# Reduction shares of the first batch tile, an optional two-step Pool fold, and the schedule of the second tile's table gathers

A Trainium2 kernel in raw Bass, reviewed for correctness before it was run.

## The reference

~~~python
import numpy as np
import jax
import jax.numpy as jnp
def _softmax(x, axis=-1):
    return jax.nn.softmax(x, axis=axis)
def _gelu(x):
    return jax.nn.gelu(x, approximate=True)
def _silu(x):
    return jax.nn.silu(x)
def _sigmoid(x):
    return jax.nn.sigmoid(x)
def _layernorm(x, axis=-1, eps=1e-05):
    m = jnp.mean(x, axis=axis, keepdims=True)
    v = jnp.var(x, axis=axis, keepdims=True)
    return (x - m) / jnp.sqrt(v + eps)
def _scatter_add(tgt, idx, src, axis=0):
    return tgt.at[idx].add(src)
def _segment_sum(src, seg, n):
    return jax.ops.segment_sum(src, seg, n)
kernel_name = 'mk_dlrm_tower_d1_rec_r8_437481'
def setup_inputs(seed: int=0):
    np.random.seed(seed)
    _w = jnp.asarray
    def _rec_inputs():
        import jax
        import jax.numpy as jnp
        _tk = jax.random.key(seed)
        dense_ctx = jax.random.normal(jax.random.fold_in(_tk, 190), (512, 16), jnp.float32)
        ids = jnp.stack([jax.random.randint(jax.random.fold_in(_tk, 200 + f), (512,), 0, v, jnp.int32) for f, v in enumerate([125000, 12500, 12500, 12500, 1000, 1250, 1250, 1000, 1250, 12500, 1000, 1000, 1000, 125000, 12500, 125000, 1000, 1250, 1000, 12500, 1000, 1000, 1250, 1000, 1250, 1250, 12500, 1250, 1000, 1250, 12500, 1000])], axis=1)
        tbl_0 = 0.05 * jax.random.normal(jax.random.fold_in(_tk, 500 + 0), (125000, 64), jnp.float32)
        tbl_1 = 0.05 * jax.random.normal(jax.random.fold_in(_tk, 500 + 1), (12500, 64), jnp.float32)
        tbl_2 = 0.05 * jax.random.normal(jax.random.fold_in(_tk, 500 + 2), (12500, 64), jnp.float32)
        tbl_3 = 0.05 * jax.random.normal(jax.random.fold_in(_tk, 500 + 3), (12500, 64), jnp.float32)
        tbl_4 = 0.05 * jax.random.normal(jax.random.fold_in(_tk, 500 + 4), (1000, 64), jnp.float32)
        tbl_5 = 0.05 * jax.random.normal(jax.random.fold_in(_tk, 500 + 5), (1250, 64), jnp.float32)
        tbl_6 = 0.05 * jax.random.normal(jax.random.fold_in(_tk, 500 + 6), (1250, 64), jnp.float32)
        tbl_7 = 0.05 * jax.random.normal(jax.random.fold_in(_tk, 500 + 7), (1000, 64), jnp.float32)
        tbl_8 = 0.05 * jax.random.normal(jax.random.fold_in(_tk, 500 + 8), (1250, 64), jnp.float32)
        tbl_9 = 0.05 * jax.random.normal(jax.random.fold_in(_tk, 500 + 9), (12500, 64), jnp.float32)
        tbl_10 = 0.05 * jax.random.normal(jax.random.fold_in(_tk, 500 + 10), (1000, 64), jnp.float32)
        tbl_11 = 0.05 * jax.random.normal(jax.random.fold_in(_tk, 500 + 11), (1000, 64), jnp.float32)
        tbl_12 = 0.05 * jax.random.normal(jax.random.fold_in(_tk, 500 + 12), (1000, 64), jnp.float32)
        tbl_13 = 0.05 * jax.random.normal(jax.random.fold_in(_tk, 500 + 13), (125000, 64), jnp.float32)
        tbl_14 = 0.05 * jax.random.normal(jax.random.fold_in(_tk, 500 + 14), (12500, 64), jnp.float32)
        tbl_15 = 0.05 * jax.random.normal(jax.random.fold_in(_tk, 500 + 15), (125000, 64), jnp.float32)
        tbl_16 = 0.05 * jax.random.normal(jax.random.fold_in(_tk, 500 + 16), (1000, 64), jnp.float32)
        tbl_17 = 0.05 * jax.random.normal(jax.random.fold_in(_tk, 500 + 17), (1250, 64), jnp.float32)
        tbl_18 = 0.05 * jax.random.normal(jax.random.fold_in(_tk, 500 + 18), (1000, 64), jnp.float32)
        tbl_19 = 0.05 * jax.random.normal(jax.random.fold_in(_tk, 500 + 19), (12500, 64), jnp.float32)
        tbl_20 = 0.05 * jax.random.normal(jax.random.fold_in(_tk, 500 + 20), (1000, 64), jnp.float32)
        tbl_21 = 0.05 * jax.random.normal(jax.random.fold_in(_tk, 500 + 21), (1000, 64), jnp.float32)
        tbl_22 = 0.05 * jax.random.normal(jax.random.fold_in(_tk, 500 + 22), (1250, 64), jnp.float32)
        tbl_23 = 0.05 * jax.random.normal(jax.random.fold_in(_tk, 500 + 23), (1000, 64), jnp.float32)
        tbl_24 = 0.05 * jax.random.normal(jax.random.fold_in(_tk, 500 + 24), (1250, 64), jnp.float32)
        tbl_25 = 0.05 * jax.random.normal(jax.random.fold_in(_tk, 500 + 25), (1250, 64), jnp.float32)
        tbl_26 = 0.05 * jax.random.normal(jax.random.fold_in(_tk, 500 + 26), (12500, 64), jnp.float32)
        tbl_27 = 0.05 * jax.random.normal(jax.random.fold_in(_tk, 500 + 27), (1250, 64), jnp.float32)
        tbl_28 = 0.05 * jax.random.normal(jax.random.fold_in(_tk, 500 + 28), (1000, 64), jnp.float32)
        tbl_29 = 0.05 * jax.random.normal(jax.random.fold_in(_tk, 500 + 29), (1250, 64), jnp.float32)
        tbl_30 = 0.05 * jax.random.normal(jax.random.fold_in(_tk, 500 + 30), (12500, 64), jnp.float32)
        tbl_31 = 0.05 * jax.random.normal(jax.random.fold_in(_tk, 500 + 31), (1000, 64), jnp.float32)
        _rk = jax.random.fold_in(_tk, 7)
        W_top1 = 0.0441942 * jax.random.normal(jax.random.fold_in(_tk, 801), (512, 512), jnp.float32)
        W_top2 = 0.0441942 * jax.random.normal(jax.random.fold_in(_tk, 802), (512, 256), jnp.float32)
        W_top3 = 0.0625 * jax.random.normal(jax.random.fold_in(_tk, 803), (256, 1), jnp.float32)
        b_top1 = jnp.zeros((512,), jnp.float32)
        b_top2 = jnp.zeros((256,), jnp.float32)
        return (dense_ctx, ids, tbl_0, tbl_1, tbl_2, tbl_3, tbl_4, tbl_5, tbl_6, tbl_7, tbl_8, tbl_9, tbl_10, tbl_11, tbl_12, tbl_13, tbl_14, tbl_15, tbl_16, tbl_17, tbl_18, tbl_19, tbl_20, tbl_21, tbl_22, tbl_23, tbl_24, tbl_25, tbl_26, tbl_27, tbl_28, tbl_29, tbl_30, tbl_31, W_top1, b_top1, W_top2, b_top2, W_top3)
    dense_ctx, ids, tbl_0, tbl_1, tbl_2, tbl_3, tbl_4, tbl_5, tbl_6, tbl_7, tbl_8, tbl_9, tbl_10, tbl_11, tbl_12, tbl_13, tbl_14, tbl_15, tbl_16, tbl_17, tbl_18, tbl_19, tbl_20, tbl_21, tbl_22, tbl_23, tbl_24, tbl_25, tbl_26, tbl_27, tbl_28, tbl_29, tbl_30, tbl_31, W_top1, b_top1, W_top2, b_top2, W_top3 = _rec_inputs()
    def _L0_rec_setup():
        import jax, jax.numpy as jnp
        import numpy as np
        FIELDS = 32
        EMBED = 64
        PAIRS = FIELDS * (FIELDS - 1) // 2
        BATCH = 256
        key = jax.random.key(seed)
        k1, k2 = jax.random.split(key)
        x = jax.random.normal(k1, (BATCH, FIELDS, EMBED), dtype=jnp.float32)
        kernel = jax.random.normal(k2, (EMBED, PAIRS, EMBED), dtype=jnp.float32) * 0.05
        return {'x': x, 'kernel': kernel}
    _L0_rec_all = _L0_rec_setup()
    _L0_rec_in = {k: v for k, v in _L0_rec_all.items() if k in ('kernel',)}
    del _L0_rec_all
    return {'dense_ctx': dense_ctx, 'ids': ids, 'tbl_0': tbl_0, 'tbl_1': tbl_1, 'tbl_2': tbl_2, 'tbl_3': tbl_3, 'tbl_4': tbl_4, 'tbl_5': tbl_5, 'tbl_6': tbl_6, 'tbl_7': tbl_7, 'tbl_8': tbl_8, 'tbl_9': tbl_9, 'tbl_10': tbl_10, 'tbl_11': tbl_11, 'tbl_12': tbl_12, 'tbl_13': tbl_13, 'tbl_14': tbl_14, 'tbl_15': tbl_15, 'tbl_16': tbl_16, 'tbl_17': tbl_17, 'tbl_18': tbl_18, 'tbl_19': tbl_19, 'tbl_20': tbl_20, 'tbl_21': tbl_21, 'tbl_22': tbl_22, 'tbl_23': tbl_23, 'tbl_24': tbl_24, 'tbl_25': tbl_25, 'tbl_26': tbl_26, 'tbl_27': tbl_27, 'tbl_28': tbl_28, 'tbl_29': tbl_29, 'tbl_30': tbl_30, 'tbl_31': tbl_31, 'W_top1': W_top1, 'b_top1': b_top1, 'W_top2': W_top2, 'b_top2': b_top2, 'W_top3': W_top3, 'L0_rec_kernel': _L0_rec_in['kernel']}
def reference(dense_ctx, ids, tbl_0, tbl_1, tbl_2, tbl_3, tbl_4, tbl_5, tbl_6, tbl_7, tbl_8, tbl_9, tbl_10, tbl_11, tbl_12, tbl_13, tbl_14, tbl_15, tbl_16, tbl_17, tbl_18, tbl_19, tbl_20, tbl_21, tbl_22, tbl_23, tbl_24, tbl_25, tbl_26, tbl_27, tbl_28, tbl_29, tbl_30, tbl_31, W_top1, b_top1, W_top2, b_top2, W_top3, L0_rec_kernel):
    import jax
    import jax.numpy as jnp
    def _L0_rec_ref(x, kernel):
        import jax, jax.numpy as jnp
        import numpy as np
        FIELDS = 32
        EMBED = 64
        PAIRS = FIELDS * (FIELDS - 1) // 2
        BATCH = 256
        iu, ju = jnp.triu_indices(FIELDS, k=1)
        p = x[:, iu, :]
        q = x[:, ju, :]
        result = jnp.einsum('bpe,fpe,bpf->bp', p, kernel, q)
        return result
    e = jnp.stack([tbl_0[ids[:, 0]], tbl_1[ids[:, 1]], tbl_2[ids[:, 2]], tbl_3[ids[:, 3]], tbl_4[ids[:, 4]], tbl_5[ids[:, 5]], tbl_6[ids[:, 6]], tbl_7[ids[:, 7]], tbl_8[ids[:, 8]], tbl_9[ids[:, 9]], tbl_10[ids[:, 10]], tbl_11[ids[:, 11]], tbl_12[ids[:, 12]], tbl_13[ids[:, 13]], tbl_14[ids[:, 14]], tbl_15[ids[:, 15]], tbl_16[ids[:, 16]], tbl_17[ids[:, 17]], tbl_18[ids[:, 18]], tbl_19[ids[:, 19]], tbl_20[ids[:, 20]], tbl_21[ids[:, 21]], tbl_22[ids[:, 22]], tbl_23[ids[:, 23]], tbl_24[ids[:, 24]], tbl_25[ids[:, 25]], tbl_26[ids[:, 26]], tbl_27[ids[:, 27]], tbl_28[ids[:, 28]], tbl_29[ids[:, 29]], tbl_30[ids[:, 30]], tbl_31[ids[:, 31]]], axis=1)
    z = _L0_rec_ref(e, L0_rec_kernel)
    z = z.reshape(z.shape[0], -1)
    h = jnp.concatenate([z, dense_ctx], axis=1)
    h = jnp.maximum(h @ W_top1 + b_top1, 0.0)
    h = jnp.maximum(h @ W_top2 + b_top2, 0.0)
    y = h @ W_top3
    return y
_drawn_inputs = setup_inputs
def setup_inputs(seed=0):
    import zlib
    import numpy as np
    out = dict(_drawn_inputs(seed))
    spreads = {'b_top1': (0.0, 0.1), 'b_top2': (0.0, 0.1)}
    factors = {'tbl_0': 6.658,
     'tbl_1': 6.055,
     'tbl_2': 5.746,
     'tbl_3': 5.832,
     'tbl_4': 4.95,
     'tbl_5': 6.513,
     'tbl_6': 5.69,
     'tbl_7': 5.001,
     'tbl_8': 5.216,
     'tbl_9': 5.757,
     'tbl_10': 5.578,
     'tbl_11': 5.78,
     'tbl_12': 5.437,
     'tbl_13': 5.076,
     'tbl_14': 6.158,
     'tbl_15': 5.742,
     'tbl_16': 5.375,
     'tbl_17': 5.756,
     'tbl_18': 4.929,
     'tbl_19': 5.691,
     'tbl_20': 5.404,
     'tbl_21': 5.953,
     'tbl_22': 5.928,
     'tbl_23': 5.596,
     'tbl_24': 6.173,
     'tbl_25': 5.558,
     'tbl_26': 5.836,
     'tbl_27': 5.573,
     'tbl_28': 6.15,
     'tbl_29': 5.679,
     'tbl_30': 5.709,
     'tbl_31': 6.16}
    for name, (base, spread) in spreads.items():
        noise = np.random.default_rng([zlib.crc32(name.encode()), seed]).standard_normal(out[name].shape)
        drawn = base * np.exp(spread * noise) if base else spread * noise
        out[name] = jnp.asarray(drawn.astype(out[name].dtype))
    for name, factor in factors.items():
        out[name] = (out[name] * factor).astype(out[name].dtype)
    return out
~~~

## The kernel before

This version passed the check below.

~~~python
from contextlib import ExitStack
import numpy as np
import concourse.bass as bass
from concourse import mybir
from concourse.alu_op_type import AluOpType as ALU
F32 = mybir.dt.float32
F32R = mybir.dt.float32r
I32 = mybir.dt.int32
ACT = mybir.ActivationFunctionType
AX_X = mybir.AxisListType.X
P = 128
FIELDS = 32
E = 64
PAIRS = FIELDS * (FIELDS - 1) // 2
UNIT = 16
QUAD = 4
SLOTS = 16
V_SLOTS = 3
P_SLOTS = 4
MORE_SLOTS = 3
PARTS = 8
K_SLOTS = 4
K_AHEAD = 3
def plan():
    def unit(side, ks, js):
        pairs = [(2 * side * k + i, 2 * side * k + side + j) for k in ks for j in js for i in range(side)]
        return dict(side=side, ks=list(ks), js=list(js), pairs=pairs)
    sq4 = [unit(4, [k], range(4)) for k in range(4)]
    sq8 = [[unit(8, [k], (2 * q, 2 * q + 1)) for q in range(4)] for k in range(2)]
    sq2 = [unit(2, range(4 * h, 4 * h + 4), range(2)) for h in range(2)]
    sq1 = [unit(1, range(8 * h, 8 * h + 8), range(1)) for h in range(2)]
    sq16 = [unit(16, [0], [j]) for j in range(16)]
    order = ([sq4[1], sq8[0][2], sq8[0][3], sq2[0], sq1[0], sq4[0], sq8[0][0], sq8[0][1]]
             + sq16[12:] + sq16[8:12] + [sq4[3], sq4[2], sq2[1], sq1[1]]
             + [sq8[1][2], sq8[1][3], sq8[1][0], sq8[1][1]] + sq16[4:8] + sq16[:4])
    full = [u for u in order if len(u["pairs"]) == UNIT]
    groups = [full[n:n + 2] for n in range(0, len(full), 2)]
    groups.insert(2, sq1)
    at = 0
    for g, group in enumerate(groups):
        for u in group:
            u["at"], u["group"] = at, g
            at += len(u["pairs"])
    assert at == PAIRS
    return order, groups
ORDER, GROUPS = plan()
UNITS = len(ORDER)
STORED = [pair for group in GROUPS for u in group for pair in u["pairs"]]
TRIU = {(i, j): i * (2 * FIELDS - i - 1) // 2 + j - i - 1 for i in range(FIELDS) for j in range(i + 1, FIELDS)}
STORED_TO_TRIU = np.array([TRIU[pair] for pair in STORED])
FIRST_USE = {q: min(n for n, u in enumerate(ORDER) if any(j // QUAD == q for _, j in u["pairs"])) for q in range(8)}
LAST_USE = {q: max(n for n, u in enumerate(ORDER) if any(j // QUAD == q for _, j in u["pairs"])) for q in range(8)}
QUADS = sorted(range(8), key=lambda q: (FIRST_USE[q], q))
GATHER_UNITS = 28
GATHER_GROUPS = (1, 0, 3, 2)
QUAD_AT = {3: -6, 2: -4, 1: -2, 0: 0, 7: 5, 6: 8, 5: 11, 4: 14}
PIECE_AT = [15, 15, 16, 16, 21, 22, 23, 24, 25, 26, 27]
def quad_schedule(tiles):
    at = {}
    for t in range(tiles):
        for q, n in QUAD_AT.items():
            c = t * UNITS + n if t or n > 0 else max(0, n + 4) // 2
            assert c <= t * UNITS + FIRST_USE[q] - (3 if t else 0)
            if q >= 4 or t:
                assert c > (t if q >= 4 else t - 1) * UNITS + LAST_USE[(q + 4) % 8]
            at.setdefault(c, []).append((t, q))
    return at
FIRST_TILE = "PDPD.DPDPDPDPDPDPDP.DPDPDPADPADA".replace(".", "D")
OTHER_TILES = "PGAP.GAPGAPGAPGAGDG.AGDAPGAPGAPG".replace(".", "D")
LAST_TILE = OTHER_TILES[:-4] + "GPDD"
def shares(tiles):
    name = dict(P="pe", D="dve", G="pool", A="act")
    rows = [FIRST_TILE] + [OTHER_TILES] * (tiles - 2) + [LAST_TILE]
    assert all(len(row) == UNITS for row in rows)
    return [name[a] for row in rows for a in row]
LAG = {"dve": 1, "pe": 3, "pool": 4}
ACT_PAIRS = 6
def interaction_tower(nc, ids, dense, tables, k_raw, w1, b1, w2, b2, w3, y):
    tiles = dense.shape[0] // P
    zd = PAIRS + dense.shape[1]
    h1_dim, h2_dim = w1.shape[-1], w2.shape[-1]
    c0, c1, c2 = zd // P, h1_dim // P, h2_dim // P
    how = shares(tiles)
    def nth(kind, count):
        return how[:count + 1].count(kind)
    def tile_end(kind, t):
        return nth(kind, (t + 1) * UNITS - 1)
    pieces = [("turn", c) for c in range(c0)] + [("one", n) for n in range(c1)] + [("two", n) for n in range(c2)]
    pieces += [("three", 0)]
    ONE, TWO, THREE = c0, c0 + c1, c0 + c1 + c2
    quads_before = quad_schedule(tiles)
    quads = [tq for c in sorted(quads_before) for tq in quads_before[c]]
    pieces_after = {}
    for t in range(1, tiles):
        for i, n in enumerate(PIECE_AT):
            pieces_after.setdefault(t * UNITS + n, []).append((t - 1, i))
    with ExitStack() as ctx:
        def sb(name, shape, dt=F32):
            return ctx.enter_context(nc.sbuf_tensor(name, shape, dt))
        def psum(name, shape):
            return ctx.enter_context(nc.psum_tensor(name, shape, F32))
        def sem(name):
            return ctx.enter_context(nc.semaphore(name))
        kk = sb("kk", [P, PAIRS * E], F32R)
        emb = [sb(f"emb{i}", [P, FIELDS, E]) for i in range(2)]
        twice = sb("twice", [P, QUAD, 2, E])
        xh = sb("xh", [P, SLOTS, P], F32R)
        xl = sb("xl", [P, SLOTS, P], F32R)
        prod = sb("prod", [P, P_SLOTS, UNIT * E])
        room = sb("room", [P, K_SLOTS, UNIT * E])
        k_high = sb("k_high", [P, 2, UNIT * E])
        z = [sb(f"z{i}", [P, zd]) for i in range(2)]
        zT = sb("zT", [P, c0, P])
        h1T = sb("h1T", [P, c1, P])
        h2T = zT[:, 0:c2, :]
        y_sb = sb("y_sb", [1, P])
        idx = sb("idx", [P, tiles * FIELDS], I32)
        ident = sb("ident", [P, P])
        b1_sb = sb("b1_sb", [P, c1])
        b2_sb = sb("b2_sb", [P, c2])
        w3_sb = sb("w3_sb", [P, c2])
        flat_room = room[:, :, :].rearrange("p a b -> p (a b)")
        w1_sb = flat_room[:, 0:c0 * h1_dim].rearrange("p (c n) -> p c n", c=c0)
        w2_sb = flat_room[:, c0 * h1_dim:c0 * h1_dim + c1 * h2_dim].rearrange("p (c n) -> p c n", c=c1)
        v = [psum(f"v{i}", [P, UNIT * E]) for i in range(V_SLOTS)]
        pT = psum("pT", [P, QUAD, P])
        partial = psum("partial", [P, 4 * P])
        ids_in = sem("ids_in")
        ident_zero, ident_ready = sem("ident_zero"), sem("ident_ready")
        gathered = [[sem(f"gathered{h}_{g}") for g in range(4)] for h in range(2)]
        k_in = [sem(f"k_in{i}") for i in range(K_SLOTS)]
        k_rounded = sem("k_rounded")
        k_high_placed = sem("k_high_placed")
        k_low = sem("k_low")
        k_moved = [sem(f"k_moved{i}") for i in range(K_SLOTS)]
        small_in = sem("small_in")
        w_in = sem("w_in")
        dense_in = [sem(f"dense_in{i}") for i in range(2)]
        quad_doubled, quad_transposed = sem("quad_doubled"), sem("quad_transposed")
        quad_high, quad_low = sem("quad_high"), sem("quad_low")
        v_ready = sem("v_ready")
        products = sem("products")
        partly = dict(pe=sem("partly_pe"), pool=sem("partly_pool"))
        summed = {kind: sem(f"summed_{kind}") for kind in ("dve", "pe", "pool", "act")}
        piece_made, piece_taken = sem("piece_made"), sem("piece_taken")
        y_out = sem("y_out")
        def group_cols(g):
            return sum(len(u["pairs"]) for u in GROUPS[g]) * E // 2
        def placed(g, half, side):
            n = len(GROUPS[g][0]["pairs"]) * E
            at = GROUPS[g][0]["at"] * E
            both = kk[64 * side:64 * side + 64, at:at + 2 * n].rearrange("p (u h c) -> p u h c", u=2, h=2)
            return both[:, :, half, :]
        def packed(buf, g, half):
            return buf[64 * half:64 * half + 64, 0:group_cols(g)].rearrange("p (u c) -> p u c", u=2)
        def ring(t):
            return [prod[:, i, :] for i in range(P_SLOTS)] + (
                [k_high[:, 0, :], k_high[:, 1, :], room[:, K_SLOTS - 1, :]] if t >= 1 else [])
        slot_of, last_in = [], []
        taken = {}
        for c in range(tiles * UNITS):
            n = len(ring(c // UNITS))
            slot_of.append(c % n)
            last_in.append(taken.get(c % n))
            taken[c % n] = c
        def products_of(c):
            return ring(c // UNITS)[slot_of[c]]
        def wait_slot(eng, c):
            b = last_in[c]
            if b is not None:
                done = partly["pe"] if how[b] == "pe" else summed[how[b]]
                eng.wait_ge(done, nth(how[b], b))
        def wait_z(eng, t):
            for kind in ("dve", "pe", "pool", "act"):
                if tile_end(kind, t):
                    eng.wait_ge(summed[kind], tile_end(kind, t))
        def piece_out(t, i):
            return pT[:, 0, :] if t < tiles - 1 else v[i % V_SLOTS][:, 0:P]
        def wait_z_free(eng, t):
            if t >= 2:
                eng.wait_ge(piece_made, (t - 2) * len(pieces) + c0)
        block = ctx.enter_context(nc.Block())
        @block.sync
        def _(sp):
            sp.dma_start(idx[:, :], ids).then_inc(ids_in, 16)
            def load_k(g):
                cols = group_cols(g)
                at = GROUPS[g][0]["at"] * E // 2
                sp.dma_start(room[:, g % K_SLOTS, 0:cols], k_raw[:, at:at + cols]).then_inc(k_in[g % K_SLOTS], 16)
            def load_dense(t):
                sp.dma_start(z[t % 2][:, PAIRS:zd], dense[t * P:(t + 1) * P, :]).then_inc(dense_in[t % 2], 16)
            for g in range(K_SLOTS):
                load_k(g)
            for g in range(len(GROUPS)):
                sp.wait_ge(k_low, g + 1)
                for half in range(2):
                    sp.dma_start(placed(g, half, 1 - half).bitcast(F32), packed(room[:, g % K_SLOTS, :], g, half)
                                 ).then_inc(k_moved[g % K_SLOTS], 16)
                if g >= 1 and g - 1 + K_SLOTS < len(GROUPS):
                    sp.wait_ge(k_moved[(g - 1) % K_SLOTS], 32 * ((g - 1) // K_SLOTS + 1))
                    load_k(g - 1 + K_SLOTS)
            for t in range(2):
                load_dense(t)
            for s in range(K_SLOTS):
                sp.wait_ge(k_moved[s], 32 * len(range(s, len(GROUPS), K_SLOTS)))
            sp.dma_start(b1_sb[:, :], b1).then_inc(small_in, 16)
            sp.dma_start(b2_sb[:, :], b2).then_inc(small_in, 16)
            sp.dma_start(w3_sb[:, :], w3).then_inc(small_in, 16)
            sp.dma_start(w1_sb, w1).then_inc(w_in, 16)
            sp.dma_start(w2_sb, w2).then_inc(w_in, 16)
            for t in range(tiles):
                if t >= 2:
                    wait_z_free(sp, t)
                    load_dense(t)
                sp.wait_ge(piece_taken, (t + 1) * len(pieces))
                sp.dma_start(y[:, t * P:(t + 1) * P], y_sb[:, :]).then_inc(y_out, 16)
            sp.wait_ge(y_out, 16 * tiles)
        @block.gpsimd
        def _(pool):
            nc.gpsimd.memset(ident[:, :], 0.0).then_inc(ident_zero, 1)
            pool.wait_ge(ident_zero, 1)
            nc.gpsimd.affine_select(out=ident[:, :], in_=ident[:, :], pattern=[[-1, P]], compare_op=ALU.not_equal,
                                    fill=1.0, base=0, channel_multiplier=1).then_inc(ident_ready, 1)
            pool.wait_ge(ids_in, 16)
            def gather(t, fields):
                for f in fields:
                    c = t * FIELDS + f
                    nc.gpsimd.indirect_dma_start(
                        emb[t % 2][:, f, :], None, tables[f],
                        bass.IndirectOffsetOnAxis(idx[:, c:c + 1], 0)).then_inc(gathered[t % 2][f // 8], 16)
            def halve(c):
                pool.wait_ge(products, c + 1)
                x = products_of(c).rearrange("p (a h e) -> p a h e", h=2, e=E // 2)
                nc.gpsimd.tensor_tensor(x[:, :, 0, :], x[:, :, 0, :], x[:, :, 1, :], ALU.add).then_inc(partly["pool"], 1)
            fields = [f for g in GATHER_GROUPS for f in range(8 * g, 8 * g + 8)]
            gather(0, fields)
            gather(1, fields)
            for t in range(tiles):
                if 1 <= t < tiles - 1:
                    pool.wait_ge(products, t * UNITS)
                for n in range(UNITS):
                    if how[t * UNITS + n] == "pool":
                        halve(t * UNITS + n)
                    if 1 <= t < tiles - 1:
                        gather(t + 1, fields[FIELDS * n // GATHER_UNITS:FIELDS * (n + 1) // GATHER_UNITS])
        @block.tensor
        def _(pe):
            pe.wait_ge(ident_ready, 1)
            quads_done, pieces_done = [0], [0]
            def transpose_quad():
                pe.wait_ge(quad_doubled, quads_done[0] + 1)
                pe.wait_ge(quad_low, quads_done[0])
                if pieces_done[0]:
                    pe.wait_ge(piece_taken, pieces_done[0])
                for r in range(QUAD):
                    x = twice[:, r, :, :].rearrange("p a e -> p (a e)")
                    last = nc.tensor.transpose(pT[:, r, :], x, ident[:, :])
                last.then_inc(quad_transposed, 1)
                quads_done[0] += 1
                return quads_done[0]
            def unit(t, n, split_count):
                u = ORDER[n]
                count = t * UNITS + n
                if t == 0:
                    g = u["group"]
                    pe.wait_ge(k_high_placed, g + 1)
                    pe.wait_ge(k_moved[g % K_SLOTS], 32 * (g // K_SLOTS + 1))
                pe.wait_ge(quad_low, split_count)
                if count >= V_SLOTS:
                    pe.wait_ge(products, count - V_SLOTS + 1)
                out, at = v[count % V_SLOTS], u["at"] * E
                side, pos = u["side"], 0
                for k in u["ks"]:
                    for j in u["js"]:
                        slot = (2 * side * k + side + j) % SLOTS
                        width = side * E
                        pieces = [(pos + o, min(512, width)) for o in range(0, width, 512)]
                        for part in (xh, xl):
                            for o, w in pieces:
                                last = nc.tensor.matmul(out[:, o:o + w], part[:, slot, :], kk[:, at + o:at + o + w],
                                                        start=part is xh, stop=part is xl)
                        pos += width
                last.then_inc(v_ready, 1)
            def sum_parts(c):
                pe.wait_ge(products, c + 1)
                order = nth("pe", c)
                if order > 1:
                    pe.wait_ge(summed["pe"], order - 1)
                x = products_of(c).rearrange("p (a g s) -> p a g s", g=E // PARTS, s=PARTS)
                out = partial[:, 0:UNIT * PARTS].rearrange("p (a s) -> p a s", s=PARTS)
                for g in range(E // PARTS):
                    last = nc.tensor.matmul(out, ident[:, :], x[:, :, g, :], start=g == 0, stop=g == E // PARTS - 1)
                last.then_inc(partly["pe"], 1)
            def layer_chunk(out, w, x, chunks, n, width=P):
                for c in range(chunks):
                    last = nc.tensor.matmul(out, w[:, c, n * width:(n + 1) * width], x[:, c, :],
                                            start=c == 0, stop=c == chunks - 1)
                return last
            def piece(t, i):
                kind, n = pieces[i]
                count = t * len(pieces) + i
                base = t * len(pieces)
                out = piece_out(t, i)
                if t < tiles - 1:
                    pe.wait_ge(quad_low, quads_done[0])
                    if count:
                        pe.wait_ge(piece_taken, count)
                elif i >= V_SLOTS:
                    pe.wait_ge(piece_taken, count - V_SLOTS + 1)
                pieces_done[0] = count + 1
                if i == 0:
                    wait_z(pe, t)
                    pe.wait_ge(dense_in[t % 2], 16 * (t // 2 + 1))
                if i == ONE and t == 0:
                    pe.wait_ge(w_in, 32)
                    pe.wait_ge(small_in, 48)
                if i in (ONE, TWO, THREE):
                    pe.wait_ge(piece_taken, base + i)
                if kind == "turn":
                    last = nc.tensor.transpose(out, z[t % 2][:, n * P:(n + 1) * P], ident[:, :])
                elif kind == "one":
                    last = layer_chunk(out, w1_sb, zT, c0, n)
                elif kind == "two":
                    last = layer_chunk(out, w2_sb, h1T, c1, n)
                else:
                    last = layer_chunk(out[0:1, :], w3_sb[:, :].unsqueeze(2), h2T, c2, 0, 1)
                last.then_inc(piece_made, 1)
            split_at = {}
            for t in range(tiles):
                for n in range(UNITS):
                    c = t * UNITS + n
                    for quad in quads_before.get(c, []):
                        split_at[quad] = transpose_quad()
                    to_sum = c >= V_SLOTS and how[c - V_SLOTS] == "pe"
                    if to_sum and t == 0:
                        sum_parts(c - V_SLOTS)
                    unit(t, n, max(split_at[t, j // QUAD] for _, j in ORDER[n]["pairs"]))
                    if to_sum and t >= 1:
                        sum_parts(c - V_SLOTS)
                    for p in pieces_after.get(c, []):
                        piece(*p)
            for c in range(tiles * UNITS - V_SLOTS, tiles * UNITS):
                if how[c] == "pe":
                    sum_parts(c)
            for i in range(len(pieces)):
                piece(tiles - 1, i)
        @block.scalar
        def _(act):
            def round_k(g):
                act.wait_ge(k_in[g % K_SLOTS], 16 * (g // K_SLOTS + 1))
                if g >= 2:
                    act.wait_ge(k_low, g - 1)
                cols = group_cols(g)
                nc.scalar.activation(k_high[:, g % 2, 0:cols].bitcast(F32R), room[:, g % K_SLOTS, 0:cols], ACT.Copy
                                     ).then_inc(k_rounded, 1)
                act.wait_ge(k_rounded, g + 1)
                for half in range(2):
                    last = nc.scalar.activation(placed(g, half, half), packed(k_high[:, g % 2, :], g, half), ACT.Copy)
                last.then_inc(k_high_placed, 1)
            def double_quad(i):
                t, q = quads[i]
                act.wait_ge(gathered[t % 2][q // 2], 128 * (t // 2 + 1))
                act.wait_ge(quad_transposed, i)
                x = emb[t % 2][:, QUAD * q:QUAD * q + QUAD, :].unsqueeze(2).broadcast_to([P, QUAD, 2, E])
                nc.scalar.activation(twice[:, :, :, :], x, ACT.Copy).then_inc(quad_doubled, 1)
            quads_done = [0]
            def round_quad(t, q):
                if quads_done[0] + 1 < len(quads):
                    double_quad(quads_done[0] + 1)
                act.wait_ge(quad_transposed, quads_done[0] + 1)
                done = (t - 1) * UNITS + LAST_USE[q + 4] + 1 if q < 4 else t * UNITS + LAST_USE[q - 4] + 1
                if done > 0:
                    act.wait_ge(v_ready, done)
                s = QUAD * q % SLOTS
                nc.scalar.activation(xh[:, s:s + QUAD, :], pT[:, :, :], ACT.Copy).then_inc(quad_high, 1)
                quads_done[0] += 1
            to_sum = []
            def sum_up(most):
                for c, a in to_sum[:most]:
                    u = ORDER[c % UNITS]
                    if a == 0:
                        act.wait_ge(products, c + 1)
                        wait_z_free(act, c // UNITS)
                    e = products_of(c)[:, a * E:(a + 1) * E]
                    at = u["at"] + a
                    last = nc.scalar.activation(e, e, ACT.Copy, accum_out=z[c // UNITS % 2][:, at:at + 1])
                    if a == UNIT - 1:
                        last.then_inc(summed["act"], 1)
                del to_sum[:most]
            def take_piece(t, i):
                kind, n = pieces[i]
                count = t * len(pieces) + i
                x = piece_out(t, i)
                if count == 0:
                    act.wait_ge(small_in, 48)
                act.wait_ge(piece_made, count + 1)
                if kind == "turn":
                    last = nc.scalar.activation(zT[:, n, :], x, ACT.Copy)
                elif kind == "one":
                    last = nc.scalar.activation(h1T[:, n, :], x, ACT.Relu, bias=b1_sb[:, n:n + 1])
                elif kind == "two":
                    last = nc.scalar.activation(h2T[:, n, :], x, ACT.Relu, bias=b2_sb[:, n:n + 1])
                else:
                    if t >= 1:
                        act.wait_ge(y_out, 16 * t)
                    last = nc.scalar.activation(y_sb[:, :], x[0:1, :], ACT.Copy)
                last.then_inc(piece_taken, 1)
            next_group = [0]
            def rounds(upto):
                while next_group[0] < min(upto, len(GROUPS)):
                    round_k(next_group[0])
                    next_group[0] += 1
            rounds(K_AHEAD)
            double_quad(0)
            for t in range(tiles):
                for n in range(UNITS):
                    c = t * UNITS + n
                    for quad in quads_before.get(c, []):
                        round_quad(*quad)
                    if t == 0:
                        rounds(ORDER[n]["group"] + 1 + K_AHEAD)
                    for p in pieces_after.get(c, []):
                        take_piece(*p)
                    if c >= V_SLOTS and how[c - V_SLOTS] == "act":
                        to_sum.extend((c - V_SLOTS, a) for a in range(UNIT))
                    sum_up(ACT_PAIRS)
            for c in range(tiles * UNITS - V_SLOTS, tiles * UNITS):
                if how[c] == "act":
                    to_sum.extend((c, a) for a in range(UNIT))
            sum_up(len(to_sum))
            for i in range(len(pieces)):
                take_piece(tiles - 1, i)
        @block.vector
        def _(dve):
            def low_k(g):
                dve.wait_ge(k_rounded, g + 1)
                cols = group_cols(g)
                raw = room[:, g % K_SLOTS, 0:cols]
                nc.vector.tensor_tensor(raw, raw, k_high[:, g % 2, 0:cols], ALU.subtract
                                        ).then_inc(k_low, 1)
            quads_done = [0]
            def low_quad(t, q):
                dve.wait_ge(quad_high, quads_done[0] + 1)
                s = QUAD * q % SLOTS
                nc.vector.tensor_tensor(xl[:, s:s + QUAD, :], pT[:, :, :], xh[:, s:s + QUAD, :].bitcast(F32),
                                        ALU.subtract).then_inc(quad_low, 1)
                quads_done[0] += 1
            seen = [set() for _ in range(tiles)]
            def multiply(t, n):
                u = ORDER[n]
                count = t * UNITS + n
                side, ks, js = u["side"], u["ks"], u["js"]
                cols = len(u["pairs"]) * E
                dve.wait_ge(v_ready, count + 1)
                if t == 1 and n == 0:
                    dve.wait_ge(k_high_placed, len(GROUPS))
                    last_slot = K_SLOTS - 1
                    dve.wait_ge(k_moved[last_slot], 32 * len(range(last_slot, len(GROUPS), K_SLOTS)))
                wait_slot(dve, count)
                for g in sorted({i // 8 for i, _ in u["pairs"]} - seen[t]):
                    dve.wait_ge(gathered[t % 2][g], 128 * (t // 2 + 1))
                    seen[t].add(g)
                x = emb[t % 2][:, 2 * side * ks[0]:2 * side * (ks[0] + len(ks)), :].rearrange(
                    "p (k s) e -> p k (s e)", k=len(ks))[:, :, 0:side * E]
                x = x.unsqueeze(2).broadcast_to([P, len(ks), len(js), side * E])
                shape = dict(k=len(ks), j=len(js))
                nc.vector.tensor_tensor(
                    products_of(count)[:, 0:cols].rearrange("p (k j c) -> p k j c", **shape),
                    v[count % V_SLOTS][:, 0:cols].rearrange("p (k j c) -> p k j c", **shape),
                    x, ALU.mult).then_inc(products, 1)
            def finish(c):
                u, kind = ORDER[c % UNITS], how[c]
                pairs = len(u["pairs"])
                if kind == "dve":
                    dve.wait_ge(products, c + 1)
                    x = products_of(c)[:, 0:pairs * E].rearrange("p (a e) -> p a e", e=E)
                else:
                    dve.wait_ge(partly[kind], nth(kind, c))
                    if kind == "pool":
                        x = products_of(c).rearrange("p (a e) -> p a e", e=E)[:, :, 0:E // 2]
                    else:
                        x = partial[:, 0:UNIT * PARTS].rearrange("p (a s) -> p a s", s=PARTS)
                nc.vector.tensor_reduce(z[c // UNITS % 2][:, u["at"]:u["at"] + pairs], x, AX_X, ALU.add
                                        ).then_inc(summed[kind], 1)
            next_group = [0]
            def lows(upto):
                while next_group[0] < min(upto, len(GROUPS)):
                    low_k(next_group[0])
                    next_group[0] += 1
            lows(K_AHEAD)
            units = tiles * UNITS
            for c in range(units + max(LAG.values())):
                t, n = divmod(c, UNITS)
                for quad in quads_before.get(c, []):
                    low_quad(*quad)
                if c < units:
                    if t == 0:
                        lows(ORDER[n]["group"] + 1 + K_AHEAD)
                    multiply(t, n)
                for kind, lag in LAG.items():
                    if lag <= c < units + lag and how[c - lag] == kind:
                        if (c - lag) % UNITS == 0:
                            wait_z_free(dve, (c - lag) // UNITS)
                        finish(c - lag)
def kernel(**inputs):
    import concourse.bacc as bacc
    from concourse.bass_utils import run_bass_kernel_spmd
    def chunks(a):
        a = np.asarray(a)
        return np.ascontiguousarray(a.reshape(a.shape[0] // P, P, -1).transpose(1, 0, 2))
    ids = np.asarray(inputs["ids"])
    tiles = ids.shape[0] // P
    k = np.asarray(inputs["L0_rec_kernel"])[:, STORED_TO_TRIU, :].reshape(E, PAIRS * E)
    halves = [[], []]
    for group in GROUPS:
        for u in group:
            n = len(u["pairs"]) * E // 2
            for half in range(2):
                at = u["at"] * E + half * n
                halves[half].append(k[:, at:at + n])
    k_raw = np.concatenate([np.concatenate(h, axis=1) for h in halves], axis=0)
    w1 = np.asarray(inputs["W_top1"])
    rows = np.concatenate([STORED_TO_TRIU, np.arange(PAIRS, w1.shape[0])])
    arrays = {
        "ids": np.ascontiguousarray(ids.reshape(tiles, P, FIELDS).transpose(1, 0, 2).reshape(P, -1)),
        "dense": np.asarray(inputs["dense_ctx"]),
        "k_raw": np.ascontiguousarray(k_raw),
        "w1": chunks(w1[rows]),
        "b1": np.ascontiguousarray(np.asarray(inputs["b_top1"]).reshape(-1, P).T),
        "w2": chunks(inputs["W_top2"]),
        "b2": np.ascontiguousarray(np.asarray(inputs["b_top2"]).reshape(-1, P).T),
        "w3": np.ascontiguousarray(np.asarray(inputs["W_top3"]).reshape(-1, P).T),
    }
    for f in range(FIELDS):
        arrays[f"tbl_{f}"] = np.asarray(inputs[f"tbl_{f}"])
    nc = bacc.Bacc("TRN2", target_bir_lowering=False, num_devices=1)
    dram = {n: nc.dram_tensor(n, a.shape, mybir.dt.from_np(a.dtype), kind="ExternalInput").ap()
            for n, a in arrays.items()}
    y = nc.dram_tensor("y", (1, tiles * P), F32, kind="ExternalOutput").ap()
    interaction_tower(nc, dram["ids"], dram["dense"], [dram[f"tbl_{f}"] for f in range(FIELDS)], dram["k_raw"],
                      dram["w1"], dram["b1"], dram["w2"], dram["b2"], dram["w3"], y)
    result = run_bass_kernel_spmd(nc, [arrays], core_ids=[0])
    return result.results[0]["y"].reshape(tiles * P, 1)
~~~

## The change

The change gives GpSimd part of the reduction work in the first batch tile, so that VectorE reduces 32 columns per pair on six units. It generalises the Pool halving into `fold`, with an optional second step under a new kind `pool4` that would leave 16 columns; no row uses that kind yet. The second tile's embedding gathers are no longer issued in one burst at the start. They are spread over the first tile's units, as the later tiles already do, so that they share the Pool queue with the new folds.

~~~diff
--- before.py
+++ after.py
@@ -64,17 +64,18 @@
             if q >= 4 or t:
                 assert c > (t if q >= 4 else t - 1) * UNITS + LAST_USE[(q + 4) % 8]
             at.setdefault(c, []).append((t, q))
     return at
-FIRST_TILE = "PDPD.DPDPDPDPDPDPDP.DPDPDPADPADA".replace(".", "D")
+FIRST_TILE = "PDPD.DPDGPDPGDPDGPD.PGDPGDAPGDPD".replace(".", "D")
 OTHER_TILES = "PGAP.GAPGAPGAPGAGDG.AGDAPGAPGAPG".replace(".", "D")
 LAST_TILE = OTHER_TILES[:-4] + "GPDD"
 def shares(tiles):
-    name = dict(P="pe", D="dve", G="pool", A="act")
+    name = dict(P="pe", D="dve", G="pool", R="pool4", A="act")
     rows = [FIRST_TILE] + [OTHER_TILES] * (tiles - 2) + [LAST_TILE]
     assert all(len(row) == UNITS for row in rows)
     return [name[a] for row in rows for a in row]
-LAG = {"dve": 1, "pe": 3, "pool": 4}
+LAG = {"dve": 1, "pe": 3, "pool": 4, "pool4": 5}
+LEFT = {"pool": E // 2, "pool4": E // 4}
 ACT_PAIRS = 6
 def interaction_tower(nc, ids, dense, tables, k_raw, w1, b1, w2, b2, w3, y):
     tiles = dense.shape[0] // P
     zd = PAIRS + dense.shape[1]
@@ -139,10 +140,12 @@
         quad_doubled, quad_transposed = sem("quad_doubled"), sem("quad_transposed")
         quad_high, quad_low = sem("quad_high"), sem("quad_low")
         v_ready = sem("v_ready")
         products = sem("products")
-        partly = dict(pe=sem("partly_pe"), pool=sem("partly_pool"))
-        summed = {kind: sem(f"summed_{kind}") for kind in ("dve", "pe", "pool", "act")}
+        partly = {kind: sem(f"partly_{kind}") for kind in ("pe", "pool", "pool4")}
+        halved = sem("halved")
+        kinds = ("dve", "pe", "pool", "pool4", "act")
+        summed = {kind: sem(f"summed_{kind}") for kind in kinds}
         piece_made, piece_taken = sem("piece_made"), sem("piece_taken")
         y_out = sem("y_out")
         def group_cols(g):
             return sum(len(u["pairs"]) for u in GROUPS[g]) * E // 2
@@ -170,9 +173,9 @@
             if b is not None:
                 done = partly["pe"] if how[b] == "pe" else summed[how[b]]
                 eng.wait_ge(done, nth(how[b], b))
         def wait_z(eng, t):
-            for kind in ("dve", "pe", "pool", "act"):
+            for kind in kinds:
                 if tile_end(kind, t):
                     eng.wait_ge(summed[kind], tile_end(kind, t))
         def piece_out(t, i):
             return pT[:, 0, :] if t < tiles - 1 else v[i % V_SLOTS][:, 0:P]
@@ -227,22 +230,29 @@
                     c = t * FIELDS + f
                     nc.gpsimd.indirect_dma_start(
                         emb[t % 2][:, f, :], None, tables[f],
                         bass.IndirectOffsetOnAxis(idx[:, c:c + 1], 0)).then_inc(gathered[t % 2][f // 8], 16)
-            def halve(c):
+            def fold(c):
                 pool.wait_ge(products, c + 1)
-                x = products_of(c).rearrange("p (a h e) -> p a h e", h=2, e=E // 2)
-                nc.gpsimd.tensor_tensor(x[:, :, 0, :], x[:, :, 0, :], x[:, :, 1, :], ALU.add).then_inc(partly["pool"], 1)
+                x = products_of(c).rearrange("p (a e) -> p a e", e=E)
+                half, quarter = E // 2, E // 4
+                once = nc.gpsimd.tensor_tensor(x[:, :, 0:half], x[:, :, 0:half], x[:, :, half:E], ALU.add)
+                if how[c] == "pool":
+                    once.then_inc(partly["pool"], 1)
+                else:
+                    once.then_inc(halved, 1)
+                    pool.wait_ge(halved, nth("pool4", c))
+                    nc.gpsimd.tensor_tensor(x[:, :, 0:quarter], x[:, :, 0:quarter], x[:, :, quarter:half], ALU.add
+                                            ).then_inc(partly["pool4"], 1)
             fields = [f for g in GATHER_GROUPS for f in range(8 * g, 8 * g + 8)]
             gather(0, fields)
-            gather(1, fields)
             for t in range(tiles):
                 if 1 <= t < tiles - 1:
                     pool.wait_ge(products, t * UNITS)
                 for n in range(UNITS):
-                    if how[t * UNITS + n] == "pool":
-                        halve(t * UNITS + n)
-                    if 1 <= t < tiles - 1:
+                    if how[t * UNITS + n] in LEFT:
+                        fold(t * UNITS + n)
+                    if t < tiles - 1:
                         gather(t + 1, fields[FIELDS * n // GATHER_UNITS:FIELDS * (n + 1) // GATHER_UNITS])
         @block.tensor
         def _(pe):
             pe.wait_ge(ident_ready, 1)
@@ -475,10 +485,10 @@
                     dve.wait_ge(products, c + 1)
                     x = products_of(c)[:, 0:pairs * E].rearrange("p (a e) -> p a e", e=E)
                 else:
                     dve.wait_ge(partly[kind], nth(kind, c))
-                    if kind == "pool":
-                        x = products_of(c).rearrange("p (a e) -> p a e", e=E)[:, :, 0:E // 2]
+                    if kind in LEFT:
+                        x = products_of(c).rearrange("p (a e) -> p a e", e=E)[:, :, 0:LEFT[kind]]
                     else:
                         x = partial[:, 0:UNIT * PARTS].rearrange("p (a s) -> p a s", s=PARTS)
                 nc.vector.tensor_reduce(z[c // UNITS % 2][:, u["at"]:u["at"] + pairs], x, AX_X, ALU.add
                                         ).then_inc(summed[kind], 1)
~~~

## The check

The check is the build for the chip, then a run in the instruction-level simulator with its race detector on. The run must end, and the outputs must be finite and agree with the reference within bounds. The ways it can end:

A. it passes
B. a data race: two accesses to the same memory (SBUF, PSUM or DRAM) that nothing orders, a PSUM bank conflict among them
C. a semaphore race: a wait that different increments can meet, or an increment or clear that is not ordered with a wait and can change what the wait sees
D. deadlock or hang: instructions wait on each other for ever, whether the build finds the cycle, the simulator stops, or the run times out
E. NaN or inf turns up in an output or on the way
F. wrong values: finite, but they differ from the reference by more than the check allows
G. a read of memory that was never written or still holds another tile's data, or an access out of bounds
H. the build refuses the kernel: no space, an operand or instruction that the hardware rules do not allow, or a check of the builder such as low-precision accumulation
I. the chip stops the program with an error

## The review, before the run

**Least trusted place: reuse of the product ring in tile 0.**

`ring(t)` gives tile 0 only the `P_SLOTS = 4` slots of `prod`; the three extra slots come only `if t >= 1`. So in tile 0 unit c+4 writes the slot that unit c used. `multiply` calls `wait_slot(dve, count)`. For a previous occupant that is not "pe", this waits on `summed[how[b]]`.

For "pool", `summed["pool"]` is incremented only by `finish`, which runs on VectorE itself. With `LAG["pool"] = 4`, `finish(c)` is emitted in trip c+4. In each trip `multiply(t, n)` comes first and the `for kind, lag in LAG.items()` loop follows.

With numbers: `FIRST_TILE` is `PDPDDDPDGPDPG...`, so index 8 is "G".
- In trip 12, `multiply(0, 12)` has slot 12 % 4 = 0 and `last_in[12] = 8`.
- `how[8] == "pool"` and `nth("pool", 8) = 1`, so VectorE waits for `summed["pool"] >= 1`.
- The only instruction that can raise it is `finish(8)`, emitted later in trip 12 on the same in-order queue.

Pool's `fold(8)` completes and raises `partly["pool"]`, but nothing on VectorE consumes it. VectorE therefore waits on itself. The other engines then stop: PE waits for `products`, ACT for `v_ready` or `quad_transposed`, and SP for `piece_taken`. This is the unsatisfiable semaphore wait that the Trainium skill's "Debugging Trainium Hangs" page lists first.

The previous version escaped this for three reasons:
- Its tile 0 had no "G". From tile 1 on the ring has seven slots, so a lag of 4 retires the unit before reuse at c+7.
- "pe" units are released by `partly["pe"]`, which PE raises, and their lag is 3.
- "dve" units have lag 1, and "act" units are summed by ACT.

The "G" units at 12, 16, 21 and 24 would close the same cycle with units 16, 20, 25 and 28. Unit 28 would not, since its slot is next taken by unit 35 and `finish(28)` runs in trip 32.

**Gathers of tile 1.** For t = 0 the slices `FIELDS * n // GATHER_UNITS` cover all 32 fields by n = 27, and later slices are empty. Each `gathered[1][g]` gets 8 × 16 = 128. `emb[1]` has no earlier user, so no wait is needed at t = 0. Tiles 2 and 3 keep their `products` wait.

**Gathers against ACT.** `double_quad(8)`, for quad (1, 3), is issued inside `round_quad` at c = 14 and needs group 1. That group is complete in Pool's program at n = 6, before any fold. Group 0 ends at n = 13, after folds 8 and 12; ACT first needs it at c = 28. Groups 3 and 2 end at n = 20 and n = 27, and ACT needs them at c = 32 and c = 40. There is no cycle here.

**`fold`.** The slices `0:half` and `half:E` match the old `h=2` split. It waits for `products >= c + 1`. The "G" positions avoid units 4 and 19, the eight-pair units. `x[:, :, 0:LEFT[kind]]` reads exactly the 32 folded columns.

**`pool4`.** No row contains "R", so the `halved` path is not emitted. `wait_z` skips a kind whose count is 0. The extra semaphores bring the total to about 44, against the 256 on the core, of which some are reserved.

**`partial`.** The new "P" positions keep the `summed["pe"] >= order - 1` guard, so one partial sum is live at a time.

**Memory and numerics.** There are no new buffers or PSUM banks. Folding in fp32 only changes the order of summation. Nothing before VectorE's trip 12 adds an unordered access, so the stop should come first.

Chances: A 3%, B 1%, C 1%, D 93%, E 0%, F 1%, G 0%, H 1%, I 0%.

Forecast: D.

## The result

The version deadlocked.

~~~text
DeadlockException: Deadlock detected!
simulate(): machine quiescent with 45 timeline(s) still parked — deadlock:
  core 0 I-106: parked on SemWait { wait: SyncWait { sync_type: semaphore, id: 117, ant_name: Some("k_low"), wait_mode: sem_ge_imm, wait_value: Some(11), wait_reg: None }, receive_overhead_ns: 0 }
  core 0 I-2616: parked on SemWait { wait: SyncWait { sync_type: semaphore, id: 117, ant_name: Some("k_low"), wait_mode: sem_ge_imm, wait_value: Some(11), wait_reg: None }, receive_overhead_ns: 8 }
  core 0 I-2618: parked on DeviceAcquire { device: Engine { engine: Activation, component: WAIT_STAGE }, role: OTHER, parts: DeviceParts { mask: 65535, mode: 0 } }
  core 0 I-2619: parked on DeviceAcquire { device: Engine { engine: Activation, component: WAIT_STAGE }, role: OTHER, parts: DeviceParts { mask: 65535, mode: 0 } }
  core 0 I-2621: parked on DeviceAcquire { device: Engine { engine: Activation, component: WAIT_STAGE }, role: OTHER, parts: DeviceParts { mask: 65535, mode: 0 } }
  core 0 I-299: parked on SemWait { wait: SyncWait { sync_type: semaphore, id: 131, ant_name: Some("products"), wait_mode: sem_ge_imm, wait_value: Some(13), wait_reg: None }, receive_overhead_ns: 35 }
  core 0 I-301: parked on DeviceAcquire { device: Engine { engine: Pool, component: WAIT_STAGE }, role: OTHER, parts: DeviceParts { mask: 65535, mode: 0 } }
  core 0 I-3437: parked on SemWait { wait: SyncWait { sync_type: semaphore, id: 138, ant_name: Some("summed_pool"), wait_mode: sem_ge_imm, wait_value: Some(1), wait_reg: None }, receive_overhead_ns: 7 }
  core 0 I-3439: parked on DeviceAcquire { device: Engine { engine: DVE, component: WAIT_STAGE }, role: OTHER, parts: DeviceParts { mask: 65535, mode: 0 } }
  core 0 I-3441: parked on DeviceAcquire { device: Engine { engine: DVE, component: WAIT_STAGE }, role: OTHER, parts: DeviceParts { mask: 65535, mode: 0 } }
  core 0 I-3443: parked on DeviceAcquire { device: Engine { engine: DVE, component: WAIT_STAGE }, role: OTHER, parts: DeviceParts { mask: 65535, mode: 0 } }
  core 0 I-3445: parked on DeviceAcquire { device: Engine { engine: DVE, component: WAIT_STAGE }, role: OTHER, parts: DeviceParts { mask: 65535, mode: 0 } }
  core 0 I-856: parked on DeviceAcquire { device: Engine { engine: PE, component: WAIT_STAGE }, role: OTHER, parts: DeviceParts { mask: 65535, mode: 0 } }
  core 0 I-856: parked on SemWait { wait: SyncWait { sync_type: semaphore, id: 137, ant_name: Some("summed_pe"), wait_mode: sem_ge_imm, wait_value: Some(4), wait_reg: None }, receive_overhead_ns: 29 }
[cut]
~~~

## Why

**The fault.** The new row puts "G" (pool) units into tile 0, where their retirement comes too late for the ring they share. Three lines disagree:

- `ring(t)` adds three slots only `if t >= 1`, so tile 0 has the four slots of `prod`. Unit c+4 takes the slot of unit c.
- `wait_slot` waits for a pool occupant with `summed[how[b]]`, which only `finish` on VectorE raises.
- `LAG` holds `"pool": 4`, so `finish(c)` is emitted in VectorE's trip c+4.

**Code order on VectorE.** Where a trip has a `multiply(t, n)`, it stands ahead of the loop `for kind, lag in LAG.items()`. The first "G" of the new row is index 8. Trip 12 is therefore:

1. `multiply(0, 12)`: slot 12 % 4 = 0, `last_in[12] = 8`, `nth("pool", 8) = 1`. It waits for `summed_pool >= 1`.
2. `finish(9)` (pe, lag 3), which would raise `summed_pe` to 4.
3. `finish(8)` (pool, lag 4), which would raise `summed_pool` to 1.

The waiter is first and the holder is behind it on the same in-order queue. VectorE waits for itself.

**The message agrees.** I-3437 is parked on `summed_pool` with value 1, and the four entries after it are parked on the DVE wait stage. The only other code that waits on this semaphore is `wait_z` on PE, whose value for tile 0 would be 6. So this is `wait_slot` for occupant 8.

The other waits shown follow from it:

- **Pool**, `products >= 13`: this is `fold(12)`, which needs the product of unit 12. Pool is past `fold(8)`, so that fold was not what was missing.
- **PE**, `summed_pe >= 4`: the first five "P" units are 0, 2, 6, 9, 11, so this is `sum_parts(11)`, the fifth. It needs `finish(9)`, item 2 above.
- **ACT and SP**, `k_low >= 11`: waits on `k_low` stand only in the scalar and sync programs. On ACT the value is that of `round_k(12)`, on SP that of loop trip g = 10. The increment comes from `low_k(10)`. By trip 12 `lows(6 + 1 + 3)` has reached only g = 9; `low_k(10)` belongs to VectorE's trip 13.

**Why the version before passed.** Its tile 0 had no "G". From tile 1 on the ring has seven slots, so a lag of 4 retires a unit before its slot returns.

**Repair.** None is shown. A one-number change that keeps the intent is `"pool": 3` in `LAG` (not run). `finish(8)` then stands in trip 11, ahead of `multiply(0, 12)`. It waits only on `fold(8)`, which needs `products >= 9`, already raised. The same holds for units 12, 16, 21 and 24, whose slots return at 16, 20, 25 and 28. This removes the cycle itself; the slot wait stays. Restoring the old `FIRST_TILE` would also remove it (not run), but gives up the offload.

**Lines with no part in it.** The `pool4` kind, `halved`, `LEFT` and the rewritten `fold` body do not cause the stop; no row has an "R". The spread gathers do not either: Pool's program is past group 1 of tile 1, which it issues by n = 6.

**Not settled.** The log is cut, with 14 of its entries shown. Nothing shows whether the new gather schedule, the tile 0 folds and the output values pass once the cycle is gone. The `pool4` path is not emitted in this version, and its lag of 5 would close the same cycle in a four-slot tile.

## On a chip

Yes, it would hang on a chip too. The wait and every increment of its semaphore sit on one engine, the wait first in program order; the Trainium skill's "PSUM — Partial Sum Buffer" says VectorE's queue is strict FIFO, and its "Debugging Trainium Hangs" names unsatisfiable semaphore waits as a cause of hangs. No chip run is shown.

## The review in hindsight

The review was right, in both letter and cause. The deciding step was to lay the ring length, the lag and the order inside one VectorE trip side by side: "`multiply(0, 12)` has slot 12 % 4 = 0 and `last_in[12] = 8`", against "`finish(8)`, emitted later in trip 12 on the same in-order queue". It also named the parked semaphore and value, `summed["pool"] >= 1`, which is what the tool printed.

The flaw is in the secondary stops. It wrote "PE waits for `products`, ACT for `v_ready` or `quad_transposed`, and SP for `piece_taken`" without counting. The run shows PE on `summed_pe >= 4`, and waits on `k_low >= 11`, which only the ACT and SP programs contain. The code would have given these: `finish(9)` is also behind `multiply(0, 12)` in trip 12, and `low_k(10)` first comes in trip 13 through `lows(ORDER[n]["group"] + 1 + K_AHEAD)`. SP's `piece_taken` waits come only after its whole kernel-loading loop. The forecast does not depend on these details.

## What to carry to other kernels

When a unit of work moves to a kind with a longer retirement lag, compare that lag with the number of ring slots in the phase where it now runs. If an engine waits for a slot to be freed and itself frees it, the freeing instruction must stand earlier in its program than the wait: here a lag of 4 on a four-slot ring, with the multiply ahead of the finishes in the trip, is one too many. A lag that passed with a seven-slot ring says nothing about a phase with four.
